# A change to a kernel

A Trainium2 kernel in raw Bass. Each change is traced through the code before it is run; then its result is given, and at the end why.

## The inputs

From the reference program:

~~~python
kernel_name = 'mk_gnn_ffn_d1_gnn_r8_36dc0c'
~~~

The reference program's inputs, by name, type and shape:

~~~text
x: float32 [1250, 1024]
src: int32 [40000]
dst: int32 [40000]
L0_gnn_W_self0: float32 [1024, 1024]
L0_gnn_W_neigh0: float32 [1024, 1024]
L0_gnn_b0: float32 [1024]
L0_gnn_W_self1: float32 [1024, 1024]
L0_gnn_W_neigh1: float32 [1024, 1024]
L0_gnn_b1: float32 [1024]
L0_ffn_W_fc: float32 [4096, 1024]
L0_ffn_W_proj: float32 [1024, 4096]
~~~

## The kernel

This version passes the check below. Parts that the changes do not touch are left out, as marked.

~~~python
from contextlib import ExitStack
import concourse.bass as bass
from concourse import mybir
F32 = mybir.dt.float32
F32R = mybir.dt.float32r
BF16 = mybir.dt.bfloat16
F16 = mybir.dt.float16
I32 = mybir.dt.int32
ALU = mybir.AluOpType
ACT = mybir.ActivationFunctionType
AX = mybir.AxisListType
ds = bass.ds
NODES, D, F, EDGES = 1250, 1024, 4096, 40000
P = 125
CHUNKS = EDGES // P
GROUP = 4
GROUPS = CHUNKS // GROUP
T = 128
TILES = (NODES + T - 1) // T
PADDED = TILES * T
LAST_ROWS = NODES - (TILES - 1) * T
KD = D // 128
HALF = 512
WINDOW = 32
SHIFT = 5
WINDOWS = PADDED // WINDOW
WINDOW_COLS = WINDOW * TILES
PER_TILE = T // WINDOW
FIRST_WINDOW = 7 * PER_TILE
COUNT_TILES = 1
SET = 3
# ... lines 32 to 38 stand in the diff
LN_STEPS = 9
SAFE_GROUPS = 8.0
assert SAFE_GROUPS * GROUP * P <= 4095
# ... lines 42 to 47 left out
GROUPS_OF_TILES = ((0, 6, ((0, 384), (384, 384))), (6, 4, ((0, 3 * T + LAST_ROWS),)))
Y_START = 16
ADDED = (2 * GROUPS_OF_TILES[0][1] * BLOCKS, 2 * GROUPS_OF_TILES[1][1] * (BLOCKS - 1))
LIF_STEPS = 3 * (STEPS - 1) + 2
# ... lines 52 to 74 stand in the diff
            w_fc, w_proj, out):
    with ExitStack() as ctx:
        def sem(name):
            return ctx.enter_context(nc.semaphore(name))
# ... lines 79 to 103 left out
        ident = put("ident", [128, 128], F32)
# ... lines 105 to 133 left out
        counts_tile, edge_col, iota, zero_w, current, src_hot, key_hot, dist = put_from(
# ... lines 135 to 187 left out
        bank = ctx.enter_context(nc.psum_tensor("bank", [128, 8, HALF], F32))
        constants = sem("constants")
        rows_in = sem("rows_in")
        edges_in = sem("edges_in")
        edge_steps = sem("edge_steps")
        edge_cols_ready = sem("edge_cols_ready")
        bounds_turned = sem("bounds_turned")
        range_ready = sem("range_ready")
        min_spread = sem("min_spread")
        held_ready = sem("held_ready")
        held_summed = sem("held_summed")
        many_steps = sem("many_steps")
        many_ready = sem("many_ready")
        table_loaded = sem("table_loaded")
        current_ready = sem("current_ready")
# ... lines 203 to 206 left out
        key_hot_ready = [sem(f"key_hot_ready{s}") for s in range(3)]
        hot_used = [sem(f"hot_used{s}") for s in range(3)]
        counts_summed = sem("counts_summed")
        counts_copied = sem("counts_copied")
        at_stored = sem("at_stored")
# ... lines 212 to 218 stand in the diff
        ln_std = sem("ln_std")
        row_ready = sem("row_ready")
# ... lines 221 to 268 left out
        SPIKE_STAGES = [[(half, 0)] * (half < LAST_HALVES) + [(h, (step + 1) // 2) for h, step in stage if step % 2 == 1]
# ... lines 270 to 272 left out
            return (lif_a, lif_b)[t % 2][:, half % 2 * HALF:(half % 2 + 1) * HALF]
        def half_of(tiles, half):
# ... lines 275 to 283 stand in the diff
            return xt[n % 2][:, h, 4 * q:4 * q + 4, :]
        def turned(l, n):
            return TILES * l + n
        def wait_taken(engine, u):
            if A0 <= u < G0:
                engine.wait_ge(pair_taken, u + 1)
            elif G0 <= u < A1:
                engine.wait_ge(row_ready, turned(1, u - G0) + 1)
            elif A1 <= u < G1:
                engine.wait_ge(pair_taken, u + 1 - TILES)
            else:
                engine.wait_ge(x1_ready, u - G1 + 1)
        def two_banks(u):
            return bank[:, 2 * (u % 2):2 * (u % 2) + 2, :]
        def range_registers(engine, name):
            return [engine.alloc_register(f"{name}_{end}{j}") for j in range(2) for end in ("first", "end")]
        def load_ranges(engine, registers, w):
            engine.load(registers, window_range[0:1, ds(2 * w, 4)])
# ... lines 302 to 307 stand in the diff
            w_dram = [v.rearrange("(k p) n -> k p n", p=128) for v in (w_neigh0, w_self0, w_neigh1, w_self1)]
            EDGE_PARTS = ((0, 112), (112, P))
            def x_rows(n):
                return x[n * T:n * T + rows_of(n), :]
            def load_w(phase, k):
                if phase > 0:
                    if k < 2:
                        sp.wait_ge(w_low, w_lows(phase - 1, k))
                    elif k < KD - 1:
                        sp.wait_ge(w_used, (KD - 1) * (phase - 1) + k + 1)
                    else:
                        sp.wait_ge(pair_done, 2 * ((A0, S0, A1)[phase - 1] + TILES))
                sp.dma_start(raw_w(k), w_dram[phase][k]).then_inc(w_in[k], 16)
            def load_x(n):
                if n >= 2:
                    sp.wait_ge(row_ready, turned(0, n - 2) + 1)
                sp.dma_start(rows[n % 2][0:rows_of(n), :], x_rows(n)).then_inc(x_in[n % 2], 16)
# ... lines 325 to 339 left out
            def store_part(stage, p):
                if stage == S0:
                    wait_taken(sp, S0 + p)
# ... lines 343 to 355 left out
            def load_at(stage, n):
                sp.wait_ge(pair_done, 2 * (stage + n - 1 if n >= 2 or stage == G0 else G0 + TILES))
# ... lines 358 to 374 stand in the diff
                if n == 1:
                    load_w(1, 0)
                    load_w(1, 1)
# ... lines 378 to 380 left out
                if n in A0_STORES:
                    store_counts(A0_STORES.index(n))
            for k in range(2, KD):
                load_w(1, k)
            for p in range(TILES):
                if p + 1 < TILES and p >= 1:
# ... lines 387 to 394 stand in the diff
            sp.wait_ge(at_stored, 16 * TILES)
            for j in range(2):
                sp.dma_start(at_raw[j][:, :, :], at_dram[j]).then_inc(at_in[j], 16)
            store_part(S0, TILES - 1)
# ... lines 399 to 450 left out
            def store_x2(n):
                sp.wait_ge(row_low, 2 * turned(2, n) + 2)
                c = (n - n0 // T) * T
                for h in (HI, LO):
                    sp.dma_start(x2_dram[:, :, h, c:c + T], xt[n % 2][:, h, :, :].bitcast(F32)).then_inc(x2_stored[n % 2], 16)
            sp.wait_ge(w_low, w_lows(3, KD - 1))
            load_fc(0, 0, 0, after_first=False)
            load_fc(1, 1, 1, after_first=False)
            for n in range(TILES):
                if n >= 1:
# ... lines 461 to 465 left out
                    if n - 1 >= n0 // T:
                        store_x2(n - 1)
            sp.wait_ge(pair_done, 2 * (G1 + TILES - 1))
            load_pr(0, 0, 0, after_first=False)
            sp.wait_ge(pair_done, 2 * (G1 + TILES))
            load_pr(1, 1, 1, after_first=False)
# ... lines 472 to 480 stand in the diff
                        load_fc(F_TILES * g + 2 * i + q, q, 2 * i + q)
                        load_pr(F_TILES * g + 2 * i + q, q, 2 * i + q)
# ... lines 483 to 491 left out
        def _(pool):
            nc.gpsimd.memset(ident[:, :], 0.0).then_inc(constants, 1)
            for first, base_value in ((window_first, 0), (window_next, WINDOW)):
                nc.gpsimd.iota(first[:, :, :], pattern=[[WINDOW, WINDOWS], [0, GROUP]], base=base_value,
                               channel_multiplier=0, allow_small_or_imprecise_dtypes=True).then_inc(constants, 1)
            pool.wait_ge(constants, 1)
# ... lines 498 to 504 left out
            nc.gpsimd.iota(iota[:, :], pattern=[[1, WINDOW_COLS]], base=0, channel_multiplier=0,
                           allow_small_or_imprecise_dtypes=True).then_inc(constants, 1)
            nc.gpsimd.memset(zero_w[:, :], 0.0).then_inc(constants, 1)
            nc.gpsimd.memset(edge_col[:, :, CHUNKS:], NO_KEY).then_inc(constants, 1)
            nc.gpsimd.memset(ones_col[:, :], 1.0).then_inc(constants, 1)
            nc.gpsimd.memset(ones_narrow[:, :], 1.0).then_inc(constants, 1)
            nc.gpsimd.memset(ones_square[:, :], 1.0).then_inc(constants, 1)
            pool.wait_ge(constants, 4)
            nc.gpsimd.tensor_copy(ident_narrow[:, :], ident[:, :]).then_inc(constants, 1)
            early_registers = range_registers(pool, "pool_early")
            registers = range_registers(pool, "pool")
            def head_of_block(i, first, end):
                pool.wait_ge(hot_used[HEAD_SET], i + 1)
                nc.gpsimd.tensor_copy(current[:, :, :], edge_col[:, :, ds(first - SET, SET)]).then_inc(current_ready, 1)
                pool.wait_ge(current_ready, i + 1)
                pool.sem_inc(current_seen, 1)
                for c in range(SET):
# ... lines 522 to 531 stand in the diff
            with pool.Fori(FIRST_WINDOW // 2, WINDOWS // 2) as pair:
                ranges = load_ranges(pool, early_registers, 2 * pair)
# ... lines 534 to 556 left out
        def _(act):
# ... lines 558 to 584 left out
            def high_of_w(phase, k):
                act.wait_ge(w_in[k], 16 * (phase + 1))
                if phase > 0 and k < 2:
                    act.wait_ge(w_used, (KD - 1) * (phase - 1) + k + 1)
                nc.scalar.activation(w[:, k, HI, :], raw_w(k), ACT.Copy).then_inc(w_high, 1)
            visit = act.alloc_register("act_visit")
# ... lines 591 to 601 stand in the diff
                        chunk = g + (SET * LOOP_SETS.index(ACT_SET) + c)
                        ins = nc.scalar.activation(dist[:, c, :], iota[0:P, 0:128], ACT.Square,
                                                   bias=edge_col[:, 0, ds(chunk, 1)], scale=-1.0)
                    ins.then_inc(dist_ready, 1)
                    act.wait_ge(dist_ready, visit)
                    act.wait_ge(hot_used[ACT_SET], visit)
# ... lines 608 to 614 stand in the diff
                act.wait_ge(counts_summed, i + 1)
                c = i % PER_TILE * WINDOW
                nc.scalar.activation(counts_tile[:, t % COUNT_TILES, :, c:c + WINDOW],
                                     bank[:, 4 + i % 2, 0:WINDOW_COLS].rearrange("p (a m) -> p a m", a=TILES),
                                     ACT.Copy).then_inc(counts_copied, 1)
            act.wait_ge(constants, 7)
# ... lines 621 to 627 left out
            standard_deviation(0, 1)
            high_of_w(0, 6)
# ... lines 630 to 653 stand in the diff
            for k in range(4, KD):
# ... lines 655 to 663 stand in the diff
                if n >= 1:
                    high_of_row(1, n - 1, ACT.Relu)
                if 2 <= n < KD:
# ... lines 667 to 700 left out
            def ffn_block(g, b, first=False, last=False):
                _, count, columns = GROUPS_OF_TILES[g]
# ... lines 703 to 744 left out
        def _(dve):
            def extent_of_chunks():
                dve.wait_ge(rows_in, 16)
                nc.vector.tensor_copy(dst_rows_f[:, :, :], dst_int[:, :, :]).then_inc(edge_steps, 1)
                dve.wait_ge(edge_steps, 1)
                nc.vector.tensor_reduce(chunk_min[:, :], dst_rows_f[:, :, :], AX.X, ALU.min).then_inc(edge_steps, 1)
                nc.vector.tensor_reduce(chunk_max[:, :], dst_rows_f[:, :, :], AX.X, ALU.max).then_inc(edge_steps, 1)
            def chunks_of_windows():
                dve.wait_ge(edge_steps, 3)
                dve.wait_ge(constants, 6)
                every_window = [GROUPS, WINDOWS, GROUP]
                nc.vector.tensor_tensor(below[:, :, :], window_next[:, :, :],
                                        chunk_min[:, :].unsqueeze(1).to_broadcast(every_window), ALU.is_gt).then_inc(edge_steps, 1)
                nc.vector.tensor_tensor(above[:, :, :], window_first[:, :, :],
                                        chunk_max[:, :].unsqueeze(1).to_broadcast(every_window), ALU.is_le).then_inc(edge_steps, 1)
                nc.vector.tensor_reduce(group_min[:, :], chunk_min[:, :], AX.X, ALU.min).then_inc(edge_steps, 1)
                nc.vector.tensor_reduce(group_max[:, :], chunk_max[:, :], AX.X, ALU.max).then_inc(edge_steps, 1)
                dve.wait_ge(edge_steps, 5)
                nc.vector.tensor_tensor(may_hold[:, :, :], below[:, :, :], above[:, :, :], ALU.mult).then_inc(edge_steps, 1)
                dve.wait_ge(edge_steps, 8)
                nc.vector.tensor_tensor(below[:, :, :], may_hold[:, :, :], from_end[:, :, :], ALU.mult).then_inc(edge_steps, 1)
                nc.vector.tensor_tensor(above[:, :, :], may_hold[:, :, :], from_start[:, :, :], ALU.mult).then_inc(edge_steps, 1)
                dve.wait_ge(edge_steps, 10)
                nc.vector.tensor_reduce(bounds[:, 0, :], below[:, :, :], AX.X, ALU.max).then_inc(edge_steps, 1)
                nc.vector.tensor_reduce(bounds[:, 1, :], above[:, :, :], AX.X, ALU.max).then_inc(edge_steps, 1)
                nc.vector.tensor_scalar(min_diag[:, :], ident[0:GROUPS, 0:GROUPS], group_min[:, 0:1], None,
                                        ALU.mult).then_inc(many_steps, 1)
            def bounds_of_windows():
                dve.wait_ge(bounds_turned, 2)
                nc.vector.tensor_reduce(bound_col[:, :], bank[0:WINDOWS, 5, 0:2 * GROUPS].rearrange("w (e g) -> w e g", e=2),
                                        AX.X, ALU.max).then_inc(edge_steps, 1)
            def keys_and_ranges():
                dve.wait_ge(edges_in, 64)
                nc.vector.tensor_scalar(tmp_int[:, 0, :], edge_int[:, 0, :], 7, None, ALU.logical_shift_right).then_inc(edge_steps, 1)
                nc.vector.tensor_scalar(tmp_int[:, 1, :], edge_int[:, 0, :], 127, None, ALU.bitwise_and).then_inc(edge_steps, 1)
                nc.vector.tensor_scalar(tmp_int[:, 2, :], edge_int[:, 1, :], SHIFT, None,
                                        ALU.logical_shift_right).then_inc(edge_steps, 1)
                dve.wait_ge(edge_steps, 16)
                dve.wait_ge(constants, 10)
                nc.vector.tensor_copy(edge_col[:, 0, 0:CHUNKS], tmp_int[:, 1, :]).then_inc(edge_cols_ready, 1)
                nc.vector.scalar_tensor_tensor(out=key_part[:, :], in0=tmp_int[:, 0, :], scalar=float(WINDOW),
                                               in1=edge_int[:, 1, :], op0=ALU.mult, op1=ALU.add).then_inc(edge_steps, 1)
                dve.wait_ge(bounds_turned, 4)
                ends = bank[0:1, 5, BOUND_ROW:BOUND_ROW + 2 * WINDOWS].rearrange("p (e w) -> p e w", e=2)
                nc.vector.tensor_scalar(range_f[:, 0, :], ends[:, 0, :], -1.0, float(CHUNKS + SET),
                                        ALU.mult, ALU.add).then_inc(edge_steps, 1)
                dve.wait_ge(edge_steps, 18)
                nc.vector.tensor_scalar(range_f[:, 0, :], range_f[:, 0, :], float(CHUNKS + SET - 1), None,
                                        ALU.min).then_inc(edge_steps, 1)
                nc.vector.scalar_tensor_tensor(out=edge_col[:, 1, 0:CHUNKS], in0=tmp_int[:, 2, :],
                                               scalar=float(WINDOW_COLS - WINDOW), in1=key_part[:, :],
                                               op0=ALU.mult, op1=ALU.add).then_inc(edge_cols_ready, 1)
                dve.wait_ge(edge_steps, 19)
                nc.vector.scalar_tensor_tensor(out=range_f[:, 1, :], in0=range_f[:, 0, :], scalar=1.0,
                                               in1=ends[:, 1, :], op0=ALU.add, op1=ALU.max).then_inc(edge_steps, 1)
                dve.wait_ge(edge_steps, 20)
                nc.vector.tensor_copy(window_range[:, :].rearrange("p (t e) -> p e t", e=2),
                                      range_f[:, :, :]).then_inc(range_ready, 1)
            def groups_of_targets():
                dve.wait_ge(min_spread, 1)
                every_min = bank[0:GROUPS, 5, SPREAD_AT:SPREAD_AT + GROUPS]
                nc.vector.tensor_scalar(held_from[:, :], every_min, group_min[:, 0:1], None, ALU.is_ge).then_inc(many_steps, 1)
                dve.wait_ge(many_steps, 2)
                nc.vector.scalar_tensor_tensor(out=held[:, :], in0=every_min, scalar=group_max[:, 0:1],
                                               in1=held_from[:, :], op0=ALU.is_le, op1=ALU.mult).then_inc(held_ready, 1)
            def most_groups():
                dve.wait_ge(held_summed, 1)
                nc.vector.tensor_reduce(many[:, 0:1], bank[0:1, 5, SPREAD_AT:SPREAD_AT + GROUPS], AX.X,
                                        ALU.max).then_inc(many_steps, 1)
                dve.wait_ge(many_steps, 3)
                nc.vector.tensor_scalar(many_int[:, 0:1], many[:, 0:1], SAFE_GROUPS, None, ALU.is_gt).then_inc(many_ready, 1)
                nc.vector.tensor_scalar(many_int[:, 1:2], many[:, 0:1], SAFE_GROUPS, None, ALU.is_le).then_inc(many_ready, 1)
# ... lines 817 to 828 stand in the diff
                        for c in range(SET):
                            chunk = g + (SET * place + c)
                            if s != ACT_SET:
                                nc.vector.tensor_scalar(src_hot[:, s, c, :], iota[0:P, 0:128],
                                                        edge_col[:, 0, ds(chunk, 1)], None, ALU.is_equal)
                            ins = nc.vector.tensor_scalar(key_hot[:, s, c, :], iota[0:P, :], float(v * WINDOW_COLS),
# ... lines 835 to 845 stand in the diff
                    nc.vector.bn_stats(stats[:, j, q, :], source[:, q * HALF:(q + 1) * HALF]).then_inc(ln_steps, 1)
                dve.wait_ge(ln_steps, LN_STEPS * i + 2)
# ... lines 848 to 851 left out
                nc.vector.tensor_scalar(newton[:, j:j + 1], mean_var[:, j, 1:2], EPS, None, ALU.add).then_inc(ln_steps, 1)
# ... lines 853 to 856 left out
                nc.vector.tensor_scalar(newton[:, j:j + 1], newton[:, j:j + 1], -0.5, 1.5, ALU.mult, ALU.add).then_inc(ln_steps, 1)
# ... lines 858 to 860 left out
                nc.vector.tensor_scalar(target[:, :], source[:, :], mean_var[:, j, 0:1], rstd[:, j:j + 1],
                                        ALU.subtract, ALU.mult).then_inc(row_ready, 1)
# ... lines 863 to 877 left out
            def low_of_z(stage, p):
                n, u = ORDER[stage][p], stage + p
                dve.wait_ge(z_high, 2 * ((TILES if stage == A1 else 0) + p) + 2)
                nc.vector.tensor_tensor(z[:, n, LO, :].rearrange("p (q c) -> p q c", q=2), two_banks(u),
                                        z[:, n, HI, :].bitcast(F32).rearrange("p (q c) -> p q c", q=2),
                                        ALU.subtract).then_inc(pair_taken, 1)
            def low_of_w(phase, k):
# ... lines 885 to 921 stand in the diff
            for k in range(4, KD):
                low_of_w(1, k)
            def take_self(stage, p):
# ... lines 925 to 927 left out
                if p == 0:
                    dve.wait_ge(bias_in, 16 * (1 if stage == S0 else 2))
# ... lines 930 to 933 left out
                if stage == S1:
                    wait_taken(dve, u)
                    dve.wait_ge(res_in[j], 16 * (p // 2 + 1))
                    nc.vector.tensor_tensor(rows[j][:, :], rows[j][:, :], rows[2 + j][:, :], ALU.add).then_inc(part_ready, 1)
# ... lines 938 to 943 left out
            def inverse_degree(n):
                dve.wait_ge(deg_done, n + 1)
                nc.vector.tensor_scalar(dinv[:, n:n + 1], bank[:, 4, n:n + 1], 1.0, None, ALU.max).then_inc(deg_steps, 1)
                dve.wait_ge(deg_steps, 2 * n + 1)
                nc.vector.reciprocal(dinv[:, n:n + 1], dinv[:, n:n + 1]).then_inc(deg_steps, 1)
            def take_aggregate(l, n):
# ... lines 950 to 956 left out
                ins = nc.vector.scalar_tensor_tensor(out=target, in0=two_banks(u), scalar=dinv[:, n:n + 1], in1=part,
                                                     op0=ALU.mult, op1=ALU.add)
                ins.then_inc((row_ready, x1_ready)[l], 1)
                if l == 1:
# ... lines 961 to 973 stand in the diff
                if n >= 1:
                    take_aggregate(0, n - 1)
                    sum_at(n)
                if n < 2:
                    low_of_w(2, n)
# ... lines 979 to 1043 left out
            def hidden_part(g, b, first=False, last=False, spiking=False):
                _, count, columns = GROUPS_OF_TILES[g]
# ... lines 1046 to 1058 left out
            def add_share(g, b, n, halves=(0, 1)):
                _, count, _ = GROUPS_OF_TILES[g]
# ... lines 1061 to 1106 left out
            def result(half):
# ... lines 1108 to 1110 left out
                nc.vector.scalar_tensor_tensor(out=part, in0=bank[:, 4 + half % 4, :],
                                               scalar=1.0 / STEPS, in1=part,
                                               op0=ALU.mult, op1=ALU.add).then_inc(result_ready, 1)
# ... lines 1114 to 1123 left out
        def _(pe):
            for s in range(3):
                pe.sem_inc(hot_used[s], 1)
            visit = pe.alloc_register("pe_visit")
            pe.reg_mov(visit, 1)
# ... lines 1129 to 1135 stand in the diff
                if s == ACT_SET:
                    pe.wait_ge(act_hot_ready, next_visit)
                pe.wait_ge(key_hot_ready[s], use)
                for c in range(SET):
# ... lines 1140 to 1159 stand in the diff
                for q in range(2):
                    if t >= 1:
                        pe.wait_ge(row_low, 2 * (t - 1) + q + 1)
                    for k in range(4):
                        c = (4 * q + k) * 128
                        ins = nc.tensor.transpose(bank[:, 6 + q, k * T:(k + 1) * T], rows[2 + n % 2][:, c:c + 128],
                                                  ident[:, :])
                    ins.then_inc(row_turned, 1)
            def dense(stage, p, between=None):
                u, phase, n = stage + p, PHASE[stage], ORDER[stage][p]
                j = p % 2
                if stage == A0:
                    pe.wait_ge(row_low, 2 * turned(0, n) + 2)
                elif p < 2:
                    if stage == A1:
                        pe.wait_ge(row_low, 2 * turned(1, n) + 2)
                else:
                    pe.wait_ge(xt_in[j], 16 * ((phase - 1) * (TILES // 2 - 1) + p // 2))
                if u >= 2:
                    wait_taken(pe, u - 2)
                for k in range(KD):
# ... lines 1181 to 1190 stand in the diff
                                                   w[:, k, b, q * HALF:(q + 1) * HALF],
                                                   start=(k == 0 and m == 0), stop=(k == KD - 1 and m == 2))
                            if k == KD - 1 and m == 2:
                                ins.then_inc(pair_done, 1)
                    if k < KD - 1 and p == TILES - 1:
                        ins.then_inc(w_used, 1)
            def turn_bounds():
                pe.wait_ge(edge_steps, 12)
                for e in range(2):
                    nc.tensor.transpose(bank[0:WINDOWS, 5, e * GROUPS:(e + 1) * GROUPS], bounds[:, e, :],
                                        ident[0:GROUPS, 0:GROUPS]).then_inc(bounds_turned, 1)
            def spread_bounds():
                pe.wait_ge(edge_steps, 13)
                for e in range(2):
                    c = BOUND_ROW + e * WINDOWS
                    nc.tensor.matmul(bank[0:1, 5, c:c + WINDOWS], bound_col[:, e:e + 1], ident[0:WINDOWS, 0:WINDOWS],
                                     start=True, stop=True).then_inc(bounds_turned, 1)
                pe.wait_ge(many_steps, 1)
                pe.wait_ge(constants, 14)
                nc.tensor.matmul(bank[0:GROUPS, 5, SPREAD_AT:SPREAD_AT + GROUPS], ones_square[:, :], min_diag[:, :],
                                 start=True, stop=True).then_inc(min_spread, 1)
            def sum_held():
# ... lines 1213 to 1234 stand in the diff
            def aggregate(l, n):
                u, j = (G0, G1)[l] + n, n % 2
                def products(left, s, exact):
                    for b in (HI, LO):
# ... lines 1239 to 1272 left out
            def ffn_block(g, b, first=False, last=False):
                _, count, columns = GROUPS_OF_TILES[g]
# ... lines 1275 to 1365 left out
~~~

## The check

Each version is built for the chip and then run in the instruction-level simulator with its race detector on. The run must end, and the outputs must be finite and agree with the reference within bounds. A version can fail by a data race, a semaphore race, a deadlock, NaN or inf, wrong values, a read of memory that it has not written, or a refusal by the build. The simulator fills memory that was never written with NaN and refuses most reads of bytes that still belong to an earlier tile.

## Change 1, to the kernel above

~~~diff
--- before.py
+++ after.py
@@ -32,7 +32,7 @@
 HEAD_SET, LOOP_SETS = 0, (1, 2)
 ACT_SET = 2
 LOOP_CHUNKS = SET * len(LOOP_SETS)
-PAD_CHUNKS = 8
+PAD_CHUNKS = 56
 NO_KEY = -1.0e6
 HI, LO = 0, 1
 EPS = 1e-5
@@ -52,23 +52,28 @@
 SPIKE_SLOTS = 13
 MEM_STEPS = 2 * (STEPS - 1)
 BOUND_ROW, SPREAD_AT = 2 * GROUPS, 2 * GROUPS + 2 * WINDOWS
-A0_STORES = (5, 9)
+A0_STORES = (5, 7, 9)
 PASSES = ((HI, HI), (HI, LO), (LO, HI))
 A0, S0, G0, A1, S1, G1 = (TILES * stage for stage in range(6))
 ORDER = {A0: list(range(TILES)), S0: [8, 9] + list(range(8)), A1: [8, 9] + list(range(8)),
          S1: [6, 7, 8, 9] + list(range(6))}
 PHASE = {A0: 0, S0: 1, A1: 2, S1: 3}
-BLOCK_SLOTS = {}
-for _unit, _ks in [(A0 + 1, (6,))] + [(A0 + n, (3,)) for n in range(2, TILES)] + [(S0 + p, (0, 2, 4, 6)) for p in range(1, 8)] + [(S0 + 8, (0, 2, 4))]:
-    for _k in _ks:
-        BLOCK_SLOTS.setdefault(_unit, []).append((_k, sum(map(len, BLOCK_SLOTS.values()))))
-assert sum(map(len, BLOCK_SLOTS.values())) == WINDOWS
+EXTRA_TURNS = {0: 8, 1: 3, 2: 2, 3: 1, 4: 1, 5: 1, 6: 1, 7: 1, 8: 1}
 def window_of(i):
     return (i + FIRST_WINDOW) % WINDOWS
 def tile_of(i):
     return window_of(i) // PER_TILE
-def blocks_of(unit):
-    return [i for _, i in BLOCK_SLOTS.get(unit, [])]
+def extra_turns(i):
+    return EXTRA_TURNS.get(window_of(i), 0)
+TURNS = [(i, j) for i in range(WINDOWS) for j in range(extra_turns(i) + 1)]
+STEP_SLOTS, _count = {}, 0
+for _unit, _ks in ([(A0 + 3, (5,))] + [(A0 + n, (3, 6)) for n in range(4, TILES - 1)] + [(A0 + 9, (2,)), (S0, (5, 6, 7))]
+                   + [(S0 + p, (0, 1, 2, 4, 5, 6)) for p in range(1, 5)] + [(S0 + p, (0, 2, 3, 5, 6)) for p in range(5, 9)]):
+    STEP_SLOTS[_unit] = list(zip(_ks, TURNS[_count:]))
+    _count += len(STEP_SLOTS[_unit])
+assert _count == len(TURNS)
+def steps_of(unit):
+    return [step for _, step in STEP_SLOTS.get(unit, [])]
 def rows_of(n):
     return LAST_ROWS if n == TILES - 1 else T
 def gnn_ffn(nc, x, dst_cols, src_cols, dst_rows, w_self0, w_neigh0, b0, w_self1, w_neigh1, b1,
@@ -212,7 +217,6 @@
         w_in = [sem(f"w_in{k}") for k in range(KD)]
         w_high = sem("w_high")
         w_low = sem("w_low")
-        w_low_pool = sem("w_low_pool")
         w_used = sem("w_used")
         x_in = [sem(f"x_in{j}") for j in range(2)]
         ln_steps = sem("ln_steps")
@@ -275,9 +279,8 @@
             return tiles[:, half // 2, half % 2 * HALF:(half % 2 + 1) * HALF]
         def raw_w(k):
             return w_raw[:, k, :] if k < 2 else w_landing[:, k, LO, :]
-        POOL_LOW = (5, 6)
         def w_lows(phase, k):
-            return KD * phase + k + 1 - (len(POOL_LOW) if phase or k > POOL_LOW[0] else 0)
+            return KD * phase + k + 1
         def row_target(l, n, h, q):
             if l == 2 and n < n0 // T:
                 return x2t0[:, 4 * q:4 * q + 4, h, n * T:(n + 1) * T]
@@ -302,6 +305,18 @@
             values = [bass.RuntimeValue.of_register_unchecked(register, min_val=SET + end, max_val=CHUNKS + 2 + end)
                       for register, end in zip(registers, (0, 1, 0, 1))]
             return values[0:2], values[2:4]
+        def turns_of_step(engine, registers, stop, i, j):
+            if i % 2 == 0 and j == 0:
+                load_ranges(engine, registers, window_of(i))
+            first, end = registers[2 * (i % 2):2 * (i % 2) + 2]
+            if j > 0:
+                engine.reg_add(first, first, LOOP_CHUNKS)
+            if j < extra_turns(i):
+                engine.reg_add(stop, first, 1)
+                end = stop
+            latest = CHUNKS + 2 + LOOP_CHUNKS * j
+            return (bass.RuntimeValue.of_register_unchecked(first, min_val=SET, max_val=latest),
+                    bass.RuntimeValue.of_register_unchecked(end, min_val=SET + 1, max_val=latest + 1))
         block = ctx.enter_context(nc.Block())
         @block.sync
         def _(sp):
@@ -358,17 +373,16 @@
                 sp.dma_start(at_raw[n % 2][:, :, :], at_dram[n]).then_inc(at_in[n % 2], 16)
             def load_bias(vector):
                 sp.dma_start(bias[:, :], vector.partition_broadcast(T)).then_inc(bias_in, 16)
+            load_x(0)
+            for k in range(3):
+                load_w(0, k)
+            load_x(1)
+            for k in range(3, KD):
+                load_w(0, k)
             sp.dma_start(dst_int[:, :, :], dst_rows.rearrange("g (h e) -> g h e", h=GROUP)).then_inc(rows_in, 16)
-            load_x(0)
-            load_w(0, 0)
             for i, columns in enumerate((src_cols, dst_cols)):
                 for a, b in EDGE_PARTS:
                     sp.dma_start(edge_int[a:b, i, :], columns[a:b, :]).then_inc(edges_in, 16)
-            for k in range(1, 4):
-                load_w(0, k)
-            load_x(1)
-            for k in range(4, KD):
-                load_w(0, k)
             for n in range(TILES):
                 if n + 2 < TILES:
                     load_x(n + 2)
@@ -387,8 +401,8 @@
                     load_xt(S0, p + 1)
                 if p >= 1:
                     store_part(S0, p - 1)
-                for i in blocks_of(S0 + p):
-                    if i % PER_TILE == PER_TILE - 1 and i // PER_TILE >= len(A0_STORES):
+                for i, j in steps_of(S0 + p):
+                    if i % PER_TILE == PER_TILE - 1 and j == extra_turns(i) and i // PER_TILE >= len(A0_STORES):
                         store_counts(i // PER_TILE)
             load_w(2, 0)
             load_w(2, 1)
@@ -472,9 +486,9 @@
             store_x1(TILES - 1)
             load_fc(2, 0, 2)
             load_pr(2, 0, 2)
-            store_x2(TILES - 1)
             load_fc(3, 1, 3)
             load_pr(3, 1, 3)
+            store_x2(TILES - 1)
             for g in range(2):
                 with sp.Fori(2 - 2 * g, F_TILES // 2) as i:
                     for q in range(2):
@@ -522,10 +536,6 @@
                     ins = nc.gpsimd.tensor_scalar(src_hot[:, HEAD_SET, c, :], iota[0:P, 0:128], current[:, 0, c:c + 1],
                                                   None, ALU.is_equal)
                 ins.then_inc(src_hot_ready, 1)
-            for k in POOL_LOW:
-                pool.wait_ge(w_high, k + 1)
-                nc.gpsimd.tensor_tensor(w[:, k, LO, :], raw_w(k), w[:, k, HI, :].bitcast(F32),
-                                        ALU.subtract).then_inc(w_low_pool, 1)
             pool.wait_ge(edge_cols_ready, 2)
             pool.wait_ge(range_ready, 1)
             pool.wait_ge(constants, 14)
@@ -591,11 +601,9 @@
             act.reg_mov(visit, 1)
             act.sem_inc(act_hot_ready, 1)
             registers = range_registers(act, "act")
-            ranges = [None]
-            def src_one_hots(i):
-                if i % 2 == 0:
-                    ranges[0] = load_ranges(act, registers, window_of(i))
-                first, end = ranges[0][i % 2]
+            stop = act.alloc_register("act_stop")
+            def src_one_hots(i, j):
+                first, end = turns_of_step(act, registers, stop, i, j)
                 with act.Fori(first, end, LOOP_CHUNKS) as g:
                     act.wait_ge(act_hot_ready, visit)
                     for c in range(SET):
@@ -608,7 +616,9 @@
                     nc.scalar.activation(src_hot[:, ACT_SET, :, :], dist[:, :, :], ACT.Relu, bias=1.0,
                                          scale=-1.0).then_inc(act_hot_ready, 1)
                     act.reg_add(visit, visit, 1)
-            def copy_counts(i):
+            def copy_counts(i, j):
+                if j < extra_turns(i):
+                    return
                 t = i // PER_TILE
                 if i % PER_TILE == 0 and t >= COUNT_TILES:
                     act.wait_ge(at_stored, 16 * (t - COUNT_TILES + 1))
@@ -630,24 +640,27 @@
             high_of_w(0, 7)
             high_of_row(0, 1, ACT.Copy)
             standard_deviation(0, 2)
-            act.wait_ge(edge_cols_ready, 2)
-            act.wait_ge(constants, 14)
-            act.wait_ge(range_ready, 1)
-            act.wait_ge(many_ready, 2)
-            src_one_hots(0)
             for n in range(1, TILES):
-                blocks = blocks_of(A0 + n)
+                steps = steps_of(A0 + n)
                 high_of_z(A0, n - 1)
                 if n + 1 < TILES:
                     high_of_row(0, n + 1, ACT.Copy)
-                copy_counts(blocks[0])
-                for i in blocks[1:]:
-                    src_one_hots(i)
-                    copy_counts(i)
+                for step in steps[0:1]:
+                    copy_counts(*step)
+                for step in steps[1:]:
+                    src_one_hots(*step)
+                    copy_counts(*step)
                 if n + 2 < TILES:
                     standard_deviation(0, n + 2)
+                if n == 2:
+                    act.wait_ge(edge_cols_ready, 2)
+                    act.wait_ge(constants, 14)
+                    act.wait_ge(range_ready, 1)
+                if n == 3:
+                    act.wait_ge(many_ready, 2)
                 if n + 1 < TILES:
-                    src_one_hots(blocks[-1] + 1)
+                    for step in steps_of(A0 + n + 1)[0:1]:
+                        src_one_hots(*step)
             for k in range(4):
                 high_of_w(1, k)
             high_of_z(A0, TILES - 1)
@@ -655,9 +668,9 @@
                 high_of_w(1, k)
             act.sem_inc(hid_relu, 2)
             for p in range(TILES):
-                for i in blocks_of(S0 + p):
-                    src_one_hots(i)
-                    copy_counts(i)
+                for step in steps_of(S0 + p):
+                    src_one_hots(*step)
+                    copy_counts(*step)
             for n in range(TILES):
                 if n < 2:
                     high_of_w(2, n)
@@ -817,12 +830,16 @@
             visit = dve.alloc_register("dve_visit")
             dve.reg_mov(visit, 1)
             registers = range_registers(dve, "dve")
-            def key_one_hots(i, v, first, end):
-                dve.wait_ge(current_ready, i + 1)
-                for c in range(SET):
-                    ins = nc.vector.tensor_scalar(key_hot[:, HEAD_SET, c, :], iota[0:P, :], float(v * WINDOW_COLS),
-                                                  current[:, 1, c:c + 1], ALU.add, ALU.is_equal)
-                ins.then_inc(key_hot_ready[HEAD_SET], 1)
+            stop = dve.alloc_register("dve_stop")
+            def key_one_hots(i, j):
+                v = window_of(i)
+                first, end = turns_of_step(dve, registers, stop, i, j)
+                if j == 0:
+                    dve.wait_ge(current_ready, i + 1)
+                    for c in range(SET):
+                        ins = nc.vector.tensor_scalar(key_hot[:, HEAD_SET, c, :], iota[0:P, :], float(v * WINDOW_COLS),
+                                                      current[:, 1, c:c + 1], ALU.add, ALU.is_equal)
+                    ins.then_inc(key_hot_ready[HEAD_SET], 1)
                 with dve.Fori(first, end, LOOP_CHUNKS) as g:
                     for place, s in enumerate(LOOP_SETS):
                         dve.wait_ge(hot_used[s], visit)
@@ -835,11 +852,6 @@
                                                           edge_col[:, 1, ds(chunk, 1)], ALU.add, ALU.is_equal)
                         ins.then_inc(key_hot_ready[s], 1)
                     dve.reg_add(visit, visit, 1)
-            ranges = [None]
-            def block_of_edges(i):
-                if i % 2 == 0:
-                    ranges[0] = load_ranges(dve, registers, window_of(i))
-                key_one_hots(i, window_of(i), *ranges[0][i % 2])
             def layer_norm(l, n, source, target):
                 i, j = turned(l, n), n % 2
                 for q in range(2):
@@ -885,37 +897,40 @@
                 dve.wait_ge(w_high, KD * phase + k + 1)
                 nc.vector.tensor_tensor(w[:, k, LO, :], raw_w(k), w[:, k, HI, :].bitcast(F32),
                                         ALU.subtract).then_inc(w_low, 1)
-            extent_of_chunks()
             norm_x(0)
-            chunks_of_windows()
             low_of_row(0, 0)
-            for k in range(2):
-                low_of_w(0, k)
-            bounds_of_windows()
-            for k in range(2, POOL_LOW[0]):
+            for k in range(4):
                 low_of_w(0, k)
             norm_x(1)
-            low_of_w(0, KD - 1)
+            for k in range(4, KD):
+                low_of_w(0, k)
             low_of_row(0, 1)
-            keys_and_ranges()
-            groups_of_targets()
             norm_x(2)
-            most_groups()
-            dve.wait_ge(range_ready, 1)
-            dve.wait_ge(edge_cols_ready, 2)
-            dve.wait_ge(constants, 14)
-            block_of_edges(0)
             for n in range(1, TILES):
-                blocks = blocks_of(A0 + n)
                 low_of_z(A0, n - 1)
+                if n == 2:
+                    bounds_of_windows()
                 if n + 1 < TILES:
                     low_of_row(0, n + 1)
-                for i in blocks[1:]:
-                    block_of_edges(i)
+                if n == 1:
+                    extent_of_chunks()
+                    chunks_of_windows()
+                elif n == 2:
+                    keys_and_ranges()
+                    groups_of_targets()
+                elif n == 3:
+                    most_groups()
+                for step in steps_of(A0 + n)[1:]:
+                    key_one_hots(*step)
                 if n + 2 < TILES:
                     norm_x(n + 2)
+                if n == 2:
+                    dve.wait_ge(range_ready, 1)
+                    dve.wait_ge(edge_cols_ready, 2)
+                    dve.wait_ge(constants, 14)
                 if n + 1 < TILES:
-                    block_of_edges(blocks[-1] + 1)
+                    for step in steps_of(A0 + n + 1)[0:1]:
+                        key_one_hots(*step)
             for k in range(4):
                 low_of_w(1, k)
             low_of_z(A0, TILES - 1)
@@ -961,13 +976,13 @@
                     dve.wait_ge(x1_ready, n + 1)
                     layer_norm(1, n, rows[j], rows[2 + j])
             for p in range(TILES):
-                blocks = blocks_of(S0 + p)
+                steps = steps_of(S0 + p)
                 if p >= 1:
                     take_self(S0, p - 1)
-                for i in blocks[1 if p else 0:]:
-                    block_of_edges(i)
-                for i in blocks_of(S0 + p + 1)[0:1]:
-                    block_of_edges(i)
+                for step in steps[1 if p else 0:]:
+                    key_one_hots(*step)
+                for step in steps_of(S0 + p + 1)[0:1]:
+                    key_one_hots(*step)
             sum_at(0)
             take_self(S0, TILES - 1)
             for n in range(TILES):
@@ -1129,7 +1144,7 @@
             next_visit = pe.alloc_register("pe_next_visit")
             pe.reg_mov(next_visit, 2)
             registers = range_registers(pe, "pe")
-            ranges = [None]
+            stop = pe.alloc_register("pe_stop")
             def products_of_set(i, s, use, start=False):
                 if s == HEAD_SET:
                     pe.wait_ge(src_hot_ready, use)
@@ -1140,20 +1155,20 @@
                     ins = nc.tensor.matmul(bank[:, 4 + i % 2, 0:WINDOW_COLS], src_hot[:, s, c, :], key_hot[:, s, c, :],
                                            start=(start and c == 0), stop=False)
                 ins.then_inc(hot_used[s], 1)
-            def block_of_edges(i):
-                if i % 2 == 0:
-                    ranges[0] = load_ranges(pe, registers, window_of(i))
-                first, end = ranges[0][i % 2]
-                if i >= 2:
-                    pe.wait_ge(counts_copied, i - 1)
-                products_of_set(i, HEAD_SET, i + 1, start=True)
+            def step_of_edges(i, j):
+                first, end = turns_of_step(pe, registers, stop, i, j)
+                if j == 0:
+                    if i >= 2:
+                        pe.wait_ge(counts_copied, i - 1)
+                    products_of_set(i, HEAD_SET, i + 1, start=True)
                 with pe.Fori(first, end, LOOP_CHUNKS) as g:
                     for s in LOOP_SETS:
                         products_of_set(i, s, visit)
                     pe.reg_add(visit, visit, 1)
                     pe.reg_add(next_visit, next_visit, 1)
-                nc.tensor.matmul(bank[:, 4 + i % 2, 0:2], zero_w[:, :], iota[0:P, 0:2], start=False,
-                                 stop=True).then_inc(counts_summed, 1)
+                if j == extra_turns(i):
+                    nc.tensor.matmul(bank[:, 4 + i % 2, 0:2], zero_w[:, :], iota[0:P, 0:2], start=False,
+                                     stop=True).then_inc(counts_summed, 1)
             def turn_row(l, n):
                 t = turned(l, n)
                 pe.wait_ge(row_ready, t + 1)
@@ -1181,10 +1196,7 @@
                     if between is not None and k in between:
                         between[k]()
                     if p == 0:
-                        if phase == 0 and k in POOL_LOW:
-                            pe.wait_ge(w_low_pool, k - POOL_LOW[0] + 1)
-                        else:
-                            pe.wait_ge(w_low, w_lows(phase, k))
+                        pe.wait_ge(w_low, w_lows(phase, k))
                     for m, (a, b) in enumerate(PASSES):
                         for q in range(2):
                             ins = nc.tensor.matmul(bank[:, 2 * (u % 2) + q, :], xt[j][:, a, k, :],
@@ -1213,22 +1225,43 @@
                 pe.wait_ge(held_ready, 1)
                 nc.tensor.matmul(bank[0:1, 5, SPREAD_AT:SPREAD_AT + GROUPS], ones_narrow[:, :], held[:, :],
                                  start=True, stop=True).then_inc(held_summed, 1)
+            def turn_bounds():
+                pe.wait_ge(edge_steps, 12)
+                for e in range(2):
+                    nc.tensor.transpose(bank[0:WINDOWS, 5, e * GROUPS:(e + 1) * GROUPS], bounds[:, e, :],
+                                        ident[0:GROUPS, 0:GROUPS]).then_inc(bounds_turned, 1)
+            def spread_bounds():
+                pe.wait_ge(edge_steps, 13)
+                for e in range(2):
+                    c = BOUND_ROW + e * WINDOWS
+                    nc.tensor.matmul(bank[0:1, 5, c:c + WINDOWS], bound_col[:, e:e + 1], ident[0:WINDOWS, 0:WINDOWS],
+                                     start=True, stop=True).then_inc(bounds_turned, 1)
+                pe.wait_ge(many_steps, 1)
+                pe.wait_ge(constants, 14)
+                nc.tensor.matmul(bank[0:GROUPS, 5, SPREAD_AT:SPREAD_AT + GROUPS], ones_square[:, :], min_diag[:, :],
+                                 start=True, stop=True).then_inc(min_spread, 1)
+            def sum_held():
+                pe.wait_ge(held_ready, 1)
+                nc.tensor.matmul(bank[0:1, 5, SPREAD_AT:SPREAD_AT + GROUPS], ones_narrow[:, :], held[:, :],
+                                 start=True, stop=True).then_inc(held_summed, 1)
             pe.wait_ge(constants, 4)
             turn_row(0, 0)
-            dense(A0, 0, {1: turn_bounds, 3: spread_bounds, 6: lambda: turn_row(0, 1)})
+            dense(A0, 0, {4: lambda: turn_row(0, 1)})
             for n in range(1, TILES):
-                between = {k: (lambda i=i: block_of_edges(i)) for k, i in BLOCK_SLOTS.get(A0 + n, [])}
+                between = {k: (lambda step=step: step_of_edges(*step)) for k, step in STEP_SLOTS.get(A0 + n, [])}
                 if n + 1 < TILES:
-                    between[4 if n == 1 else 1] = lambda: turn_row(0, n + 1)
-                if n == 1:
-                    between[3] = sum_held
+                    between[1 if n > 2 else 2] = lambda: turn_row(0, n + 1)
                 if n == 2:
+                    between[0], between[5] = turn_bounds, spread_bounds
+                if n == 3:
+                    between[0] = sum_held
+                if n == 4:
                     pe.wait_ge(many_ready, 2)
                     many_edges = pe.value_load(many_int[0:1, 0:1], min_val=0, max_val=1)
                     few_edges = pe.value_load(many_int[0:1, 1:2], min_val=0, max_val=1)
                 dense(A0, n, between)
             for p in range(TILES):
-                dense(S0, p, {k: (lambda i=i: block_of_edges(i)) for k, i in BLOCK_SLOTS.get(S0 + p, [])})
+                dense(S0, p, {k: (lambda step=step: step_of_edges(*step)) for k, step in STEP_SLOTS.get(S0 + p, [])})
             def degree(n):
                 pe.wait_ge(at_sum_ready, n + 1)
                 nc.tensor.matmul(bank[:, 4, n:n + 1], at_sum[:, :], ones_col[:, :], start=True, stop=True).then_inc(deg_done, 1)
~~~

### Trace

1. Hunks in order.
   - `PAD_CHUNKS` 8 to 56 widens `edge_col`.
   - `A0_STORES` becomes (5, 7, 9).
   - `BLOCK_SLOTS` becomes `EXTRA_TURNS`, `TURNS` and `STEP_SLOTS`.
   - `w_low_pool` and `POOL_LOW` go, and `w_lows` becomes `KD * phase + k + 1`.
   - `turns_of_step` is new, with one `stop` register each on act, dve and pe.
   - sp loads x and w first and the edge inputs later; its count stores follow (i, j); `store_x2(TILES - 1)` moves behind two loads.
   - act, dve and pe run steps (i, j). The preparation (`extent_of_chunks` to `most_groups`) moves to A0+1..A0+3. `turn_bounds`, `spread_bounds` and `sum_held` (bank 5) are redefined with the same text and moved to A0+2 and A0+3.

2. Does `assert _count == len(TURNS)` hold? WINDOWS = 1280/32 = 40. The extras sum to 8+3+2+6 = 19, so there are 59 turns. Slots: A0+3 has 1, A0+4..8 have 10, A0+9 has 1, S0 has 3, S0+1..4 have 24, S0+5..8 have 20. The sum is 59, so the assert holds.

3. Placement. `window_of(0)` = 28, so windows 0..8 are i = 12..20.
   - A0+3 holds i=0, A0+4 holds 1, 2, A0+5 holds 3, 4, on to A0+9 with 11.
   - S0 holds (12,0..2), S0+1 (12,3..8), S0+2 (13,0..3),(14,0),(14,1), S0+3 (14,2),(15,0),(15,1),(16,0),(16,1),(17,0).
   - S0+4 ends at (20,0), S0+5 holds (20,1),21..24, and S0+8 holds 35..39.

4. Registers: could a turn use a stale `first`? The range is loaded on even i at j=0, for windows w and w+1. Odd i uses `registers[2:4]`. Window 0 (i=12) adds 6 per turn to register 0 only, and nothing reloads it before i=14. For j < extra, `stop = first + 1` gives exactly one trip. The last turn runs to the loaded end. The three engines walk `TURNS` in one order, and each value is rebuilt from its register after the rewrite, so their trip counts agree.

5. Bounds. The largest `first` is 322, plus 48 at j=8, so 370. The largest chunk is 370+5 = 375. `edge_col` has 320+56 = 376 columns and the pool fills `edge_col[:, :, CHUNKS:]` with NO_KEY. Even if a last turn with first >= end ran once, it would stay inside, on every engine alike. The static limits (`latest`, `latest + 1`) yield the same 375.

6. Are extra chunks counted twice? The head takes first-3..first-1, and turns then advance by 6 without repetition. A chunk past the range either has no edge of window v, so its keys miss the comparison, or is padding at -1e6, which misses too. On act, relu(1 - 1e12) is 0. The counts are unchanged.

7. PSUM groups. `start` is set only by the head set at j=0, and the closing matmul comes only at the last j. i=12 stays in bank 4 through nine turns, while dense uses banks 0..3 and transposes use 6, 7. No other `first_mm` falls in bank 4 between. `copy_counts` returns early until the last j, so `counts_summed` and `counts_copied` remain one per i. PE waits `counts_copied` i-1 only at j=0.

8. Bank 5. `turn_bounds` at A0+2 k=0 waits `edge_steps` 12, from DVE at n=1. `bounds_of_windows` is the 13th step, which `spread_bounds` at k=5 awaits. `sum_held` at A0+3 awaits `held_ready`. The first count in bank 5 is i=1 at A0+4, behind `pe.wait_ge(many_ready, 2)`, so after `most_groups` has read it. The read of `ends` and the `min_spread` matmul write different columns of bank 5 with no order between them. The Trainium skill's PSUM page says same bank and quadrant collide when simultaneous. That missing order was there before, with the same waits, but the pair may now sit closer in time. The bytes are disjoint, so this remains a residual risk.

9. Deadlock at the start. DVE: norm 0, low row 0, w 0..3, norm 1, w 4..7, low row 1, norm 2. PE at A0 k=4 turns row 1, needing norm 1, which precedes w 4. At n=1, row 2 is turned at k=2 after norm 2. At n=2, row 3 needs norm 3, issued at DVE n=1 after the chunk work; that waits `rows_in` and `constants` 6, and none of the sp and pool lines ahead waits on DVE.
   - `keys_and_ranges` needs `bounds_turned` 4 from A0+2 k=5. PE reaches it, because `bounds_of_windows` precedes `low_of_row(0, 3)` and `keys_and_ranges`.

10. Can `key_one_hots(0, 0)` at the end of n=2 block DVE too early? Its second trip needs PE at A0+3 k=5. Before that PE needs row 3 low, `held_ready` and norm 4 for `turn_row(0, 4)` at k=1; all three precede it on DVE. Act builds src for step 0 after `standard_deviation(0, 4)`. At n=3 act waits `many_ready`, which needs `held_summed` from A0+3 k=0; no cycle. At n=4, DVE does key 2, norm 6, key 3, and act copies 1, then 2, then std 6; PE needs norm 6 only at A0+5 k=1.

11. Count stores. Tile 0 ends at i=3 (A0+5), tile 1 at i=7 (A0+7), tile 2 at i=11 (A0+9), matching (5, 7, 9). Act at i=4 waits `at_stored` 16, at i=12 waits 48. In S0 the store of i=15 is at p=3, i=19 at p=4, i=35 and 39 at p=8. i=36 waits 144, met by the store after 35. sp passes `store_part(S0, p - 1)` because DVE takes p-1 before all but the first of its steps.

12. Weights. With the pool part gone, DVE adds all eight increments of `w_low` per phase, matching `w_lows`. The removed pool waits concerned only those subtractions. PE at p=0 waits `w_lows(phase, k)`, and reload waits `w_used` or `w_lows`, so writes stay ordered.

13. `store_x2(9)` after `load_fc(3, 1, 3)`: xt[1] has no later row in the printed loop. Those loads wait on early FFN blocks, whose first group uses `x2t0`. Whether a block waits `x2_stored` stands in left-out lines. Likewise the overlays of `put_from`, which would matter for preparation that now runs beside `z` writes, are left out. `edge_col` grows 384 bytes per partition; its total cannot be formed.

14. The printed lines show consistent counts, orders and bounds. The riskiest new access is `edge_col` at chunk 375, closed by `PAD_CHUNKS = 56` and the NO_KEY memset. Remaining doubt lies with unseen overlays, the bank-5 neighbours and the moved store. The forecast is a pass.

Verdict before the run: it passes the check (chance of passing: 73 in 100).

### Result

The version failed with a data race.

~~~text
PsumBankConflict: PSUM bank conflict (core 0): DVE READ(bank) and the earlier PE WRITE(bank) both use PSUM bank 5, partitions 0-31, and nothing orders them: the earlier instruction is PE instruction #163 and engine DVE is only synchronized with PE instructions through #162.
Prior Instruction I-10056 :  PE Matmult wait:S[constants]>=14 out=[dt.float32@bank_set+2800:[[4096, 80], [1, 80]]] in=[dt.float32@min_diag_103_set:[[80, 80], [1, 80]], dt.float32@ones_square_104_set:[[80, 80], [1, 80]]] start_tensor_calc=True stop_tensor_calc=True tile_size=(128, 128) tile_position=(0, 0)  update:S[min_spread]++1
Current Instruction I-3964 : DVE TensorScalarPtr wait:S[bounds_turned]>=4 out=[dt.float32@range_f_102_set:[[80, 1], [1, 40]]] in=[dt.float32@bank_set+2720:[[4096, 1], [1, 40]], -1, 323] op0=AluOpType.mult reverse0=False op1=AluOpType.add reverse1=False apply_transpose=False is_tensor_scalar_addr=False is_scalar_tensor_tensor=False is_tensor_tensor_scan=False negate_second_output=False  update:S[edge_steps]++1
~~~

## Trying a fix

Step 8 names this pair: DVE's first read of `ends` (columns from 2720) waits only `bounds_turned` 4, while PE instruction #163, the `min_spread` matmul, still writes bank 5 at 2800. `keys_and_ranges` must also await `min_spread`; its other bank 5 reads then follow.

~~~diff
--- before.py
+++ after.py
@@ -799,4 +799,5 @@
                                                in1=edge_int[:, 1, :], op0=ALU.mult, op1=ALU.add).then_inc(edge_steps, 1)
                 dve.wait_ge(bounds_turned, 4)
+                dve.wait_ge(min_spread, 1)
                 ends = bank[0:1, 5, BOUND_ROW:BOUND_ROW + 2 * WINDOWS].rearrange("p (e w) -> p e w", e=2)
                 nc.vector.tensor_scalar(range_f[:, 0, :], ends[:, 0, :], -1.0, float(CHUNKS + SET),
~~~

The only bank 5 writer left open when `ends` is read is the `min_spread` matmul, and the new wait closes that. It needs `many_steps` 1, incremented by DVE at n=1, and `constants` 14, likely complete without `keys_and_ranges`, so no cycle is expected. No count or space changes. Unseen overlays of `put_from`, now that one-hots precede `most_groups`, and the moved `store_x2` could still show a second fault. Chance of passing: 77 in 100.

The patched version passed the check.

The run confirms that awaiting `min_spread` closes the conflict; the patched version was not run on a chip. The patch cures the fault and gives up any overlap of the first `ends` read with that matmul. Issuing the `SPREAD_AT` matmul ahead of the other two in the later `spread_bounds`, behind its own waits and the wait for `edge_steps` 13, is another place to mend. That `constants` 14 is "likely complete" rests partly on left-out lines. The doubts about overlays and the moved store brought no failure.

## Why change 1 failed

The rule is in the message and on the Trainium skill's PSUM page: two engines in one bank and quadrant must be ordered, whatever the addresses. Before the change, `low_of_row(0, 1)` ran ahead of `keys_and_ranges`; its left-out wait likely covered a transpose issued after the matmul. If the accesses overlap in time, a chip raises `PSUM_COLLISION` and the read may be wrong (not run).

The trace in hindsight. Step 8 found the pair, then dismissed it: "That missing order was there before, with the same waits." Only the textual waits were the same. The order supplied by later PE work was assumed not to exist.

The printed diff shows where that order was likely lost. Before, `{1: turn_bounds, 3: spread_bounds, 6: lambda: turn_row(0, 1)}` put a transpose after the `SPREAD_AT` matmul. After, `between[1 if n > 2 else 2]` turns row 3 at k=2, ahead of `spread_bounds` in `between[5]`, so `low_of_row(0, 3)` likely covers nothing later than k=2.

Step 8 then called it "a residual risk" because "The bytes are disjoint", although the page it cited counts bank and quadrant, not bytes. An unordered pair of that kind is a failure in the check, so step 14's pass did not follow. Step 12 is also incomplete: it says that a reload "waits `w_used` or `w_lows`", but in `load_w` the last one, k=7, waits `pair_done`; that plays no part in the failure. The 59 slots of step 2 and the reach of chunk 375 in step 5 recount correctly.

To carry over. When a change moves PE work that writes a PSUM bank in several matmuls, check that each of those writes is ordered before or after every read by another engine in that bank and quadrant, including matmuls counted on another semaphore. Where the reader's own wait does not cover an earlier write, find which later PE event ordered the pair before and whether it still comes after that write.
